# Stacked attention, feed-forward and normalisation layers over a batch of sixteen sequences

A Trainium2 kernel in raw Bass, and a series of changes to it. Each change is traced through the code, then its result is given.

The kernel runs three stages, `layer0`, `layer1` and `layers23`, each as one block with a program per engine. In `layer1` eight rounds of 32 units (16 heads by two batch entries) flow through scores, maximum, exponential, normalisation, transposition, the product with the values and the product with `wo`, every stage from the exponential on lagging the scores by a fixed number of steps. Operands of its large products are split into a rounded F32R part and a remainder, and sums of cross products recover the precision. Its semaphores made by `event` carry a credit of one round given by the sync engine, and `at(i, k)` turns a round and a unit into the awaited count. Ring buffers such as `prob` (four slots), `pT` and `aT` (two slots each) are reused once the count of their last reader is reached.

## The inputs

The reference program's inputs, by name, type and shape:

~~~text
x: float32 [16, 128, 256]
ctx_2048: float32 [16, 128, 256]
mask_1x1xSxS2_fc1: float32 [1, 1, 128, 128]
mask_Bx1xSxS2_ff1: float32 [16, 1, 128, 128]
L0_xattn_ln1_s: float32 [256]
L0_xattn_ln1_b: float32 [256]
L0_xattn_w_qkv: float32 [256, 768]
L0_xattn_b_qkv: float32 [768]
L0_xattn_w_ao: float32 [256, 256]
L0_xattn_b_ao: float32 [256]
L0_xattn_ln2_s: float32 [256]
L0_xattn_ln2_b: float32 [256]
L0_xattn_w_q: float32 [256, 256]
L0_xattn_b_q: float32 [256]
L0_xattn_w_kv: float32 [256, 512]
L0_xattn_b_kv: float32 [512]
L0_xattn_w_co: float32 [256, 256]
L0_xattn_b_co: float32 [256]
L0_xattn_ln3_s: float32 [256]
L0_xattn_ln3_b: float32 [256]
L0_xattn_w1: float32 [256, 1024]
L0_xattn_b1: float32 [1024]
L0_xattn_w2: float32 [1024, 256]
L0_xattn_b2: float32 [256]
L1_xattn_Wqkv0: float32 [3072, 128]
L1_xattn_Wqkv1: float32 [3072, 128]
L1_xattn_Winj0: float32 [3072, 128]
L1_xattn_Winj1: float32 [3072, 128]
L1_xattn_Wo: float32 [128, 1024]
L1_xattn_bo: float32 [128]
L1_xattn_r_w_bias: float32 [16, 64]
L2_xattn_Wq: float32 [16, 128]
L2_xattn_bq: float32 [16]
L2_xattn_Wk: float32 [16, 128]
L2_xattn_bk: float32 [16]
L2_xattn_Wv: float32 [128, 128]
L2_xattn_bv: float32 [128]
L3_xattn_theta_w: float32 [64, 128]
L3_xattn_theta_b: float32 [64]
L3_xattn_phi_w: float32 [64, 128]
L3_xattn_phi_b: float32 [64]
L3_xattn_g_w: float32 [64, 128]
L3_xattn_g_b: float32 [64]
L3_xattn_w_w: float32 [128, 64]
L3_xattn_w_b: float32 [128]
L3_xattn_bn_gamma: float32 [128]
L3_xattn_bn_beta: float32 [128]
L3_xattn_bn_mean: float32 [128]
L3_xattn_bn_var: float32 [128]
~~~

## The kernel

This version passes the check below. Parts that the changes do not touch are left out, as marked.

~~~python
from contextlib import ExitStack
import numpy as np
import concourse.bass as bass
from concourse import mybir
F32 = mybir.dt.float32
F32R = mybir.dt.float32r
ALU = mybir.AluOpType
ACT = mybir.ActivationFunctionType
AX = mybir.AxisListType
P = 128
B = 16
D = 256
G = 4
ROUNDS = B // G
EPS = 1e-5
H0, HD0 = 16, 16
QUAD = 4
F0 = 1024
H1, HD1 = 16, 64
NQ = H1 * HD1
BANK = 512
class Event:
    def __init__(self, ctx, nc, name, per, unit=1, credit=1):
        self.sem = ctx.enter_context(nc.semaphore(name))
        self.per, self.unit, self.credit = per * unit, unit, credit
    def at(self, i, k=0):
        return self.sem, (i + 1) * self.per + (k + 1) * self.unit
# ... lines 28 to 35 left out
    def psum(self, name):
        return self.banks[self.place[name][0]]
# ... lines 38 to 50 left out
COLS = {}
# ... lines 52 to 56 left out
NCOLS = sum(n for _, n in COLS.values())
ROWS = {n: k * D for k, n in enumerate(("bv0", "bao", "bcv", "bco", "b2", "bvpg"))}
def program(nc, x, ctx_in, ctxT, smask, cmask, cols_in, rows_in, wqkv_in, wao_in, wq_in, wkv_in, wco_in,
            w1_in, w2_in, wz_in, wi_in, wo_in, wqk2_in, wvpg_in, theta_in, ww_in, out, dbg=None, phases="ABC"):
    with ExitStack() as ctx:
        def sb(name, shape, c=ctx):
            return c.enter_context(nc.sbuf_tensor(name, shape, F32))
        psum = ctx.enter_context(nc.psum_tensor("psum", [P, 8, BANK], F32))
# ... lines 65 to 70 left out
        wz0_raw, wz1_raw, wi0_raw = (raw_place.enter_context(nc.sbuf_tensor(n, [P, 3 * NQ], F32)) for n in (
            "wz0_raw", "wz1_raw", "wi0_raw"))
        l1_weights_in = ctx.enter_context(nc.semaphore("l1_weights_in"))
# ... lines 74 to 79 left out
        wzl0, wzl1, wil0 = (ctx.enter_context(nc.sbuf_tensor(n, [P, 3 * NQ], F32R)) for n in (
# ... lines 81 to 85 left out
        if dbg is not None:
            s_dbg = ctx.enter_context(nc.semaphore("s_dbg"))
# ... lines 88 to 90 left out
                def _(sp):
                    sp.dma_start(dbg.rearrange("b p d -> p b d"), xs[:, :, :]).then_inc(s_dbg, 16)
                    sp.wait_ge(s_dbg, 16)
def layer0(nc, v):
# ... lines 95 to 97 left out
    NB = 2
    TOK = NB * P
    R0 = B // NB
    U = NB * H0 // QUAD
    STEPS = 2 * U
    RE, RT, RK = 4, 2, 4
    L_E, L_T, L_P, L_V, LEAD_K = 1, 3, 4, 5, 2
    VSTEP = P + HD0
    with ExitStack() as ctx:
        def sb(name, shape):
            return ctx.enter_context(nc.sbuf_tensor(name, shape, F32))
        def sem(name):
            return ctx.enter_context(nc.semaphore(name))
        events = []
        def event(name, per, unit=1, credit=1):
            e = Event(ctx, nc, name, per, unit, credit)
            events.append(e)
            return e
# ... lines 116 to 188 left out
        BESIDE = {0: [("T2", -3)], 1: [("f0", -3)], 2: [("T0", 0), ("f1", -3)], 3: [("q", 0)], 4: [("k", 0)],
# ... lines 190 to 192 left out
        BODIES = R0 + 3
        LIKE = 5
# ... lines 195 to 214 left out
        def at(event, j, g, s):
            w = unit(j, g, s)
            return event.at(w[3], w[4]) if w else None
# ... lines 218 to 224 left out
        def _(sp):
            for e in events:
                sp.nop().then_inc(e.sem, e.credit * e.per)
            def load_x(i):
                sp.dma_start(x_in[:, :, :], v["x"].rearrange("b s d -> s b d")[:, bass.ds(i * NB, NB), :])\
                    .then_inc(input_in.sem, 16)
            def load_ctx(i):
                sp.dma_start(cT[:, :, :], v["ctxT"].rearrange("(c p) t -> p c t", c=2)[:, :, bass.ds(i * TOK, TOK)])\
                    .then_inc(ctxT_in.sem, 16)
            def load_mask(i):
                sp.dma_start(cross_mul[:, :, :], v["cmask"].rearrange("b q k -> q b k")[:, bass.ds(i * NB, NB), :])\
                    .then_inc(cross_mask_in.sem, 16)
            def next_x(i):
                sp.wait_ge(*ln_done[0].at(i - 1))
                sp.wait_ge(*residual_biased[0].at(i - 1))
                load_x(i)
            def next_ctx(i):
                sp.wait_ge(*middle.full("cv", i - 1))
                load_ctx(i)
            def next_mask(i):
                sp.wait_ge(*scores_mul.at(i + 1, U - 1))
                load_mask(i)
            load_x(0)
            sp.dma_start(cols[:, :], v["cols_in"]).then_inc(w_cols, 16)
            sp.dma_start(wqkv[:, :, :], v["wqkv_in"].rearrange("(c p) n -> p c n", p=P)).then_inc(w_qkv, 16)
            sp.dma_start(rows[:, :], v["rows_in"].partition_broadcast(P)).then_inc(w_rows, 16)
            sp.dma_start(self_mul[:, :], v["smask"]).then_inc(w_mask, 16)
            load_ctx(0)
            load_mask(0)
            for w, src, s in ((wkv, "wkv_in", w_kv), (wao, "wao_in", w_ao), (wq, "wq_in", w_q),
                              (wco, "wco_in", w_co), (w1, "w1_in", w_1), (w2, "w2_in", w_2)):
                sp.dma_start(w[:, :, :], v[src].rearrange("(c p) n -> p c n", p=P)).then_inc(s, 16)
            next_x(1)
            next_x(2)
            next_ctx(1)
            for w, src, c in ((wz0_raw, "wz_in", 0), (wz1_raw, "wz_in", 1), (wi0_raw, "wi_in", 0)):
                sp.dma_start(w[:, :], v[src][c * P:(c + 1) * P, :]).then_inc(l1_weights_in, 16)
            with sp.Fori(2, R0 - 1) as j:
                next_mask(j - 1)
                next_x(j + 1)
                next_ctx(j)
            next_mask(R0 - 2)
            next_ctx(R0 - 1)
            next_mask(R0 - 1)
            sp.wait_ge(w_mask, 16)
            sp.wait_ge(l1_weights_in, 48)
# ... lines 271 to 337 left out
        def _(pe):
# ... lines 339 to 342 left out
            def full(name, ins):
                ins.then_inc(banks_of(name).fills(name), 1)
# ... lines 345 to 399 left out
            def scores(a, i, u, ri, n):
# ... lines 401 to 405 left out
                nc.tensor.matmul(score_bank[n % 2], qT[a][:, quad // 2, b * P:(b + 1) * P],
                                 km[:, n % RK, :], start=True, stop=True).then_inc(scores_done.sem, 1)
            def turn(ri, n):
                pe.wait_ge(*probs_done.at(ri, n))
# ... lines 410 to 414 left out
            def times_v(a, i, u, ri, n):
                b, quad = divmod(u, QUAD)
                half, q = divmod(quad, 2)
                pe.wait_ge(*probsT_done.at(ri, n))
                if u == 0:
                    pe.wait_ge(*(middle.out("cv", i) if a else entry.out("v", i)))
                if q == 0:
                    pe.wait_ge(*heads_out.at(ri, n // 2 - 1))
                for h in range(QUAD):
                    j = QUAD * q + h
                    last = nc.tensor.matmul(pv_bank[:, 0:P], vm[a][:, b, half, j * P:(j + 1) * P],
                                            ring_t[:, n % RT, h * P:(h + 1) * P], start=j == 0, stop=j == 7)
                last.then_inc(pv_done.sem, 1)
# ... lines 428 to 451 left out
        def _(act):
# ... lines 453 to 496 left out
            def copy_turned(ri, n):
                act.wait_ge(*turned.at(ri, n))
                act.wait_ge(*pv_done.at(ri, n - RT))
                nc.scalar.copy(ring_t[:, n % RT, :], turn_bank).then_inc(probsT_done.sem, 1)
            def copy_heads(a, i, u, ri, n):
                b, quad = divmod(u, QUAD)
                if u == 1:
                    act.wait_ge(*(post.full("co", i - 1) if a else middle.full("o", i - 1)))
                act.wait_ge(*pv_done.at(ri, n))
                nc.scalar.copy(oT[a][:, quad // 2, b * P:(b + 1) * P], pv_bank[:, 0:P]).then_inc(heads_out.sem, 1)
            def body(j, g):
                for s in range(STEPS):
# ... lines 509 to 516 left out
                    for name, i in beside(j, g, s - 1):
                        if name[0] == "f":
                            gate(i, int(name[1]))
                    w = unit(j, g, s - L_V)
                    if w and w[2] % 2 == 1:
                        copy_heads(*w)
# ... lines 523 to 525 left out
        def _(dve):
# ... lines 527 to 535 left out
            def normalise(i, k, src, turned_before):
                dve.wait_ge(*rstd_done[k].at(i))
                dve.wait_ge(*turned_before)
                for b in range(NB):
                    last = nc.vector.tensor_scalar(ln[k][:, b, :], src[:, b, :], mean_var[:, k, b, 0:1],
                                                   rstd[:, k, b:b + 1], ALU.subtract, ALU.mult)
                last.then_inc(ln_done[k].sem, 1)
            def spread_values(i, name, a, bias, j, g):
# ... lines 544 to 596 left out
            def softmax_step(j, g, s):
# ... lines 598 to 613 left out
                if now:
                    dve.wait_ge(*scores_mul.at(ri, n))
                    nc.vector.tensor_tensor(e, e, add, ALU.add).then_inc(scores_add.sem, 1)
                    dve.wait_ge(*scores_add.at(ri, n))
                    nc.vector.tensor_reduce(neg_max[:, n % RE, :], e, AX.X, ALU.max, negate=True)\
                        .then_inc(max_done.sem, 1)
            def body(j, g):
# ... lines 621 to 657 left out
def layer1(nc, v):
# ... lines 659 to 662 left out
    NB = 2
    R1 = B // NB
    UNITS = H1 * NB
    RE, RT = 4, 2
    L_E, L_T, L_P, L_V, L_O, L_W = 1, 2, 3, 4, 5, 1
    SCALE = HD1 ** -0.5
    with ExitStack() as ctx:
        def sb(name, shape, dt=F32):
            return ctx.enter_context(nc.sbuf_tensor(name, shape, dt))
        def sem(name):
            return ctx.enter_context(nc.semaphore(name))
        events = []
        def event(name, per, unit=1):
            e = Event(ctx, nc, "l1_" + name, per, unit)
            events.append(e)
            return e
        def place(name, shape):
            with nc.sbuf_tensor(name + "_raw", shape, F32) as raw:
                pass
            return raw, sb(name, shape, F32R)
        wi1_raw, wil1 = place("wil1", [P, 3 * NQ])
        wo_raw, wol = place("wol", [P, H1, P])
        wz = [[sb(f"wzh{c}", [P, 3 * NQ], F32R) for c in range(2)], [wzl0, wzl1]]
        wi = [[sb(f"wih{c}", [P, 3 * NQ], F32R) for c in range(2)], [wil0, wil1]]
        wo = [sb("woh", [P, H1, P], F32R), wol]
        zu = [sb(f"zu{p}", [P, 2, 2, NB, P], F32R) for p in ("h", "l")]
        q = [sb(f"q{p}", [P, 2, 2, 2, NB, P], F32R) for p in ("h", "l")]
        k = [sb(f"k{p}", [P, 2, 2, NB, P], F32R) for p in ("h", "l")]
        vs = sb("vs", [P, 2, NB, 2, 4, 2, HD1], F32R)
        plain = sb("plain", [P, RE * BANK + 3 * NB * D])
        prob = plain[:, 0:RE * BANK].rearrange("p (s n) -> p s n", s=RE)
        ub, y, ysq = (plain[:, RE * BANK + j * NB * D:RE * BANK + (j + 1) * NB * D].rearrange(
            "p (b d) -> p b d", b=NB) for j in range(3))
        pT = [sb(f"pT{p}", [P, RT, BANK], F32R) for p in ("h", "l")]
        aT = [sb(f"aT{p}", [P, RT, D], F32R) for p in ("h", "l")]
        neg_max = sb("l1_neg_max", [P, RE, 2])
        z_sum = sb("l1_z_sum", [P, RE, 2])
        z_inv = sb("l1_z_inv", [P, RE, 2])
        var_eps = sb("l1_var_eps", [P, 4])
        rstd = sb("l1_rstd", [P, 4])
        diag = ysq.rearrange("p b (h c) -> p (b h) c", h=2)
        score_bank = [psum[:, j, :] for j in range(2)]
        turn_bank = [psum[:, 2 + j, :] for j in range(2)]
        pv_bank = psum[:, 4, :]
        wo_bank = [psum[:, 7, b * D:(b + 1) * D] for b in range(NB)]
        HALF = 3 * NQ // 2
        parts = [tuple(w[:, h * HALF:(h + 1) * HALF] for w in (hi, lo, raw)) for h in range(2)
                 for hi, lo, raw in ((wz[0][0], wz[1][0], wz0_raw), (wz[0][1], wz[1][1], wz1_raw),
                                     (wi[0][0], wi[1][0], wi0_raw), (wi[0][1], wi[1][1], wi1_raw))]
        wo_parts = [tuple(w[:, g * 8:(g + 1) * 8, :].rearrange("p h o -> p (h o)") for w in (*wo, wo_raw))
                    for g in range(2)]
        wi_in, wo_in = sem("l1_wi_in"), sem("l1_wo_in")
        hi_made, lo_made, wo_hi_made, wo_lo_made = (sem(n) for n in (
            "weights_hi_made", "weights_lo_made", "wo_hi_made", "wo_lo_made"))
        names = ["q0", "k0", "v0b0", "v0b1", "q1", "k1", "q2", "k2", "v1b0", "v1b1", "q3", "k3", "mean", "var",
                 "q4", "k4", "v2b0", "v2b1", "q5", "k5", "inv0", "inv1", "q6", "k6", "v3b0", "v3b1",
# ... lines 719 to 721 left out
        events += work.full_ev + work.out_ev
        work_hi = event("work_hi", len(made))
        u_in = event("u_in", 1, 16)
        zu_hi = event("zu_hi", 2)
        zu_lo = event("zu_lo", 2)
        scores_done = event("scores_done", UNITS)
        max_done = event("max_done", UNITS)
        exp_done = event("exp_done", UNITS)
        z_inv_done = event("z_inv_done", UNITS)
        probs_done = event("probs_done", UNITS)
        turned = event("turned", UNITS)
        pT_hi = event("pT_hi", UNITS)
        pT_lo = event("pT_lo", UNITS)
        pv_done = event("pv_done", UNITS)
        aT_hi = event("aT_hi", UNITS)
        aT_lo = event("aT_lo", UNITS)
        wo_done = event("wo_done", UNITS)
        y_done = event("y_done", 1)
        centred = event("centred", 1)
        squared = event("squared", 1)
        rstd_done = event("rstd_done", 1)
        diagonal = event("diagonal", 1)
        zeroed = sem("l1_zeroed")
        def unit(n):
            n %= UNITS
            return n // 4, n % 4 // 2, n % 2
        def work_at(t):
            s, r = divmod(t, 4)
            nxt = (s + 1) % 8
            if r < 2:
                return "qk"[r] + str(nxt), int(s == 7)
            return (f"v{nxt // 2}b{r - 2}", int(s == 7)) if s % 2 == 1 else (None, 0)
        T_Y, T_MEAN, T_VAR, T_INV, T_ZU = L_O, 10, 11, 18, 26
        def work_to_round(i, t, last):
            n = t - L_W
            name, ahead = work_at(n % UNITS)
            ahead += -1 if n < 0 else 0
            return (name, i + ahead) if name and not (last and ahead == 1) else (None, 0)
        def tile_of(name):
            slot = int(name[1]) % 2
            if name[0] == "q":
                return [[(w[h * HD1:(h + 1) * HD1, slot, h, :, :, :].rearrange("p c b l -> p (c b l)"))
                         for w in q] for h in range(2)]
            if name[0] == "k":
# ... lines 766 to 768 left out
        def work_psum(name):
            ps = work.psum(name)
            return ps if name[0] != "v" else ps.rearrange("p (c f) -> p c f", f=HD1)
        def rounds(eng, body, tail):
            body(0, first=True, last=False)
            with eng.Fori(1, R1 - 1) as i:
                body(i, first=False, last=False)
            body(R1 - 1, first=False, last=True)
            tail(R1)
        block = ctx.enter_context(nc.Block())
        @block.sync
        def _(sp):
            for e in events:
                sp.nop().then_inc(e.sem, e.per)
            def load_u(i):
                sp.dma_start(ub[:, :, :], v["ctx_in"].rearrange("b p d -> p b d")[:, bass.ds(i * NB, NB), :])\
                    .then_inc(u_in.sem, 16)
            load_u(0)
            for h in range(2):
                sp.dma_start(wi1_raw[:, h * HALF:(h + 1) * HALF],
                             v["wi_in"][P:2 * P, h * HALF:(h + 1) * HALF]).then_inc(wi_in, 16)
                sp.wait_ge(wi_in, 16 * (h + 1))
            for half in range(2):
                sp.dma_start(wo_raw[half * HD1:(half + 1) * HD1, :, :], v["wo_in"].rearrange(
                    "(h r) o -> r h o", r=HD1)).then_inc(wo_in, 16)
            with sp.Fori(1, R1) as i:
                sp.wait_ge(*zu_lo.at(i - 1, 1))
                load_u(i)
        @block.gpsimd
        def _(pool):
            def norm(i, n):
                pool.wait_ge(*z_inv_done.at(i, n))
                e = prob[:, n % RE, :].rearrange("p (t c) -> p t c", t=2)
                pool.tensor_tensor(e, e, z_inv[:, n % RE, :].unsqueeze(2).broadcast_to([P, 2, D]), ALU.mult)\
                    .then_inc(probs_done.sem, 1)
            def inverse_std(i, name):
                pool.wait_ge(*work.out(name, i))
                pool.tensor_tensor(rstd[:, :], var_eps[:, :], half_neg[:, 0:4], ALU.pow).then_inc(rstd_done.sem, 1)
            def body(i, first, last):
                for t in range(UNITS):
                    if t >= L_E or not first:
                        norm(i, t - L_E)
                    if t == T_VAR + 1:
                        inverse_std(i, "var")
            def tail(i):
                for t in range(L_E):
                    norm(i, t - L_E)
                inverse_std(i, "k0")
            pool.memset(q[0][:, :, :, :, :, :].bitcast(F32), 0.0).then_inc(zeroed, 1)
            pool.memset(q[1][:, :, :, :, :, :].bitcast(F32), 0.0).then_inc(zeroed, 1)
            for g, (hi, lo, raw) in enumerate(wo_parts):
                pool.wait_ge(wo_hi_made, g + 1)
                pool.tensor_tensor(lo, raw, hi.bitcast(F32), ALU.subtract).then_inc(wo_lo_made, 1)
            rounds(pool, body, tail)
        @block.tensor
        def _(pe):
            mm = nc.tensor.matmul
            def project(i, name):
                ps = work.psum(name)
                pe.wait_ge(*work.free(name, i))
                pe.wait_ge(*zu_lo.at(i, 1))
                for c in range(2):
                    o = ps[:, c * D:(c + 1) * D]
                    for s, w in enumerate((wz, wi)):
                        for wp, xp in ((0, 0), (0, 1), (1, 0)):
                            flags = {"start": (s, wp, xp) == (0, 0, 0), "stop": (s, wp, xp) == (1, 1, 0)}
                            if name[0] in "qk":
                                at = "qk".index(name[0]) * NQ + int(name[1]) * P
                                last = mm(o, w[wp][c][:, at:at + P],
                                          zu[xp][:, s, c, :, :].rearrange("p b l -> p (b l)"), **flags)
                            else:
                                at = 2 * NQ + int(name[1]) * D
                                last = mm(o, zu[xp][:, s, c, int(name[3]), :], w[wp][c][:, at:at + D], **flags)
                last.then_inc(work.fills(name), 1)
            def scores(i, n):
# ... lines 844 to 848 left out
                for qt in range(2):
                    for qp, kp in ((0, 0), (0, 1), (1, 0)):
                        last = mm(score_bank[n % 2][:, qt * D:(qt + 1) * D], q[qp][:, pair % 2, h, qt, b, :],
                                  k[kp][:, pair % 2, :, b, :], start=(qp, kp) == (0, 0), stop=(qp, kp) == (1, 0))
                last.then_inc(scores_done.sem, 1)
# ... lines 854 to 862 left out
            def times_v(i, n):
                pair, h, b = unit(n)
                if n % 8 == 0:
                    pe.wait_ge(*work.out(f"v{pair // 2}b0", i))
                    pe.wait_ge(*work.out(f"v{pair // 2}b1", i))
                pe.wait_ge(*pT_lo.at(i, n))
                pe.wait_ge(*aT_lo.at(i, n - 1))
                for kt in range(2):
                    w = vs[:, pair // 2 % 2, b, kt, 2 * (pair % 2) + h, :, :].rearrange("p s f -> p (s f)")
                    for pp in range(2):
                        last = mm(pv_bank[:, 0:D], w, pT[pp][:, n % RT, kt * D:(kt + 1) * D],
                                  start=(kt, pp) == (0, 0), stop=(kt, pp) == (1, 1))
                last.then_inc(pv_done.sem, 1)
            def times_wo(i, n):
                pair, h, b = unit(n)
                head = 2 * pair + h
                pe.wait_ge(*aT_lo.at(i, n))
                if head == 0:
                    pe.wait_ge(*y_done.at(i))
                for wp, ap in ((0, 0), (0, 1), (1, 0)):
                    last = mm(wo_bank[b], wo[wp][:, head, :], aT[ap][:, n % RT, :],
                              start=(head, b, wp, ap) == (0, 0, 0, 0),
                              stop=head == H1 - 1 and (wp, ap) == (1, 0), skip_group_check=True)
                last.then_inc(wo_done.sem, 1)
            def mean(i, name):
                pe.wait_ge(*work.free(name, i))
                pe.wait_ge(*y_done.at(i))
                mm(work.psum(name), mean_w[:, :], y[:, :, :].rearrange("p b d -> p (b d)"),
                   start=True, stop=True).then_inc(work.fills(name), 1)
            def variance(i, name):
                pe.wait_ge(*work.free(name, i))
                pe.wait_ge(*squared.at(i))
                for j in range(4):
                    last = mm(work.psum(name)[:, j:j + 1], ysq[:, j // 2, j % 2 * P:(j % 2 + 1) * P],
                              mean_w[:, 0:1], start=True, stop=True)
                last.then_inc(work.fills(name), 1)
            def spread(i, name, b):
                pe.wait_ge(*work.free(name, i))
                pe.wait_ge(*diagonal.at(i))
                for j in range(2):
                    last = mm(work.psum(name)[:, j * P:(j + 1) * P], mean_w[:, :],
                              diag[:, 2 * b + j, :], start=True, stop=True)
                last.then_inc(work.fills(name), 1)
            def body(i, first, last):
                for t in range(UNITS):
                    scores(i, t)
                    if t >= L_V or not first:
                        times_v(i, t - L_V)
                    if first and t == L_O:
                        pe.wait_ge(wo_lo_made, len(wo_parts))
                    if t >= L_O or not first:
                        times_wo(i, t - L_O)
                    name, ahead = work_at(t)
                    if name and not (last and ahead):
                        project(i + ahead, name)
                    if t == T_MEAN:
                        mean(i, "mean")
                    if t in (T_INV, T_INV + 1):
                        spread(i, f"inv{t - T_INV}", t - T_INV)
                    if t >= L_T or not first:
                        turn(i, t - L_T)
                    if t == T_VAR:
                        variance(i, "var")
            def tail(i):
                for t in range(L_O):
                    if t < L_V:
                        times_v(i, t - L_V)
                    times_wo(i, t - L_O)
                    if t < L_T:
# ... lines 932 to 937 left out
            for name in names[:4]:
                pe.wait_ge(lo_made, len(parts) // 2 if name in ("q0", "k0") else len(parts))
                project(0, name)
            rounds(pe, body, tail)
        @block.scalar
        def _(act):
            def exponentials(i, n):
                act.wait_ge(*max_done.at(i, n))
                act.wait_ge(*turned.at(i, n - RE))
                for qt in range(2):
                    last = nc.scalar.activation(prob[:, n % RE, qt * D:(qt + 1) * D],
                                                score_bank[n % 2][:, qt * D:(qt + 1) * D], ACT.Exp,
                                                bias=neg_max[:, n % RE, qt:qt + 1],
                                                accum_out=z_sum[:, n % RE, qt:qt + 1])
                last.then_inc(exp_done.sem, 1)
            def round_probs(i, n):
                act.wait_ge(*turned.at(i, n))
                act.wait_ge(*pv_done.at(i, n - RT))
                nc.scalar.copy(pT[0][:, n % RT, :], turn_bank[n % 2]).then_inc(pT_hi.sem, 1)
            def round_heads(i, n):
                act.wait_ge(*pv_done.at(i, n))
                act.wait_ge(*wo_done.at(i, n - RT))
                nc.scalar.copy(aT[0][:, n % RT, :], pv_bank[:, 0:D]).then_inc(aT_hi.sem, 1)
            def round_work(i, name):
                act.wait_ge(*work.full(name, i))
                tile, ps = tile_of(name), work_psum(name)
                if name[0] == "q":
                    for h in range(2):
                        at = slice(h * HD1, (h + 1) * HD1)
                        last = nc.scalar.activation(tile[h][0], ps[at, :], ACT.Identity,
                                                    bias=col("rwb", int(name[1]))[at, :])
                elif name[0] == "k":
                    last = nc.scalar.activation(tile[0], ps, ACT.Identity, scale=SCALE)
                else:
                    last = nc.scalar.copy(tile[0], ps)
                last.then_inc(work_hi.sem, 1)
            def round_z(i):
                if not isinstance(i, int) or i > 0:
                    act.wait_ge(*work.full("k7", i - 1))
                nc.scalar.copy(zu[0][:, 0, :, :, :], xs[:, bass.ds(i * NB, NB), :].rearrange(
                    "p b (c l) -> p c b l", c=2)).then_inc(zu_hi.sem, 1)
            def round_u(i):
                act.wait_ge(*u_in.at(i))
                nc.scalar.copy(zu[0][:, 1, :, :, :], ub[:, :, :].rearrange("p b (c l) -> p c b l", c=2))\
                    .then_inc(zu_hi.sem, 1)
            def body(i, first, last):
                for t in range(UNITS):
                    if t >= L_E or not first:
                        exponentials(i, t - L_E)
                    if t >= L_P or not first:
                        round_probs(i, t - L_P)
                    name, r = work_to_round(i, t, last)
                    if name and (t >= L_W or not first):
                        round_work(r, name)
                    if t >= L_V or not first:
                        round_heads(i, t - L_V)
                    if t == T_ZU and not last:
                        round_z(i + 1)
                    if t == T_ZU + 1 and not last:
                        round_u(i + 1)
            def tail(i):
                for t in range(L_V):
                    if t < L_E:
                        exponentials(i, t - L_E)
                    if t < L_P:
                        round_probs(i, t - L_P)
                    round_heads(i, t - L_V)
            round_z(0)
            act.wait_ge(l1_weights_in, 48)
            for n, (hi, lo, raw) in enumerate(parts):
                if n % 4 == 3:
                    act.wait_ge(wi_in, 16 * (n // 4 + 1))
                nc.scalar.copy(hi, raw).then_inc(hi_made, 1)
                if n == 3:
                    round_u(0)
            act.wait_ge(zeroed, 2)
            for name in names[:4]:
                round_work(0, name)
                if name == "k0":
                    act.wait_ge(wo_in, 32)
                    for hi, lo, raw in wo_parts:
                        nc.scalar.copy(hi, raw).then_inc(wo_hi_made, 1)
            rounds(act, body, tail)
        @block.vector
        def _(dve):
            def maxima(i, n):
                dve.wait_ge(*scores_done.at(i, n))
                dve.wait_ge(*exp_done.at(i, n - RE))
                nc.vector.tensor_reduce(neg_max[:, n % RE, :], score_bank[n % 2].rearrange("p (t c) -> p t c", t=2),
                                        AX.X, ALU.max, negate=True).then_inc(max_done.sem, 1)
            def inverse_sums(i, n):
                dve.wait_ge(*exp_done.at(i, n))
                dve.wait_ge(*probs_done.at(i, n - RE))
                nc.vector.reciprocal(z_inv[:, n % RE, :], z_sum[:, n % RE, :]).then_inc(z_inv_done.sem, 1)
            def rest_probs(i, n):
                dve.wait_ge(*pT_hi.at(i, n))
                nc.vector.tensor_tensor(pT[1][:, n % RT, :], turn_bank[n % 2], pT[0][:, n % RT, :].bitcast(F32),
                                        ALU.subtract).then_inc(pT_lo.sem, 1)
            def rest_heads(i, n):
                dve.wait_ge(*aT_hi.at(i, n))
                nc.vector.tensor_tensor(aT[1][:, n % RT, :], pv_bank[:, 0:D], aT[0][:, n % RT, :].bitcast(F32),
                                        ALU.subtract).then_inc(aT_lo.sem, 1)
            def rest_work(i, name):
                dve.wait_ge(*work_hi.at(i, made.index(name)))
                tile, ps = tile_of(name), work_psum(name)
                if name[0] == "q":
                    for h in range(2):
                        at = slice(h * HD1, (h + 1) * HD1)
                        hi, lo = tile[h]
                        last = nc.vector.scalar_tensor_tensor(
                            out=lo, in0=ps[at, :], scalar=col("rwb", int(name[1]))[at, :], in1=hi.bitcast(F32),
                            op0=ALU.add, op1=ALU.subtract)
                elif name[0] == "k":
                    last = nc.vector.scalar_tensor_tensor(out=tile[1], in0=ps, scalar=SCALE,
                                                          in1=tile[0].bitcast(F32), op0=ALU.mult, op1=ALU.subtract)
                else:
                    last = nc.vector.tensor_tensor(tile[1], ps, tile[0].bitcast(F32), ALU.subtract)
                last.then_inc(work.reads(name), 1)
            def rest_z(i):
                dve.wait_ge(*zu_hi.at(i, 0))
                z = xs[:, bass.ds(i * NB, NB), :].rearrange("p b (c l) -> p c b l", c=2)
                nc.vector.tensor_tensor(zu[1][:, 0, :, :, :], z, zu[0][:, 0, :, :, :].bitcast(F32), ALU.subtract)\
                    .then_inc(zu_lo.sem, 1)
            def rest_u(i):
                dve.wait_ge(*zu_hi.at(i, 1))
                nc.vector.tensor_tensor(zu[1][:, 1, :, :, :], ub[:, :, :].rearrange("p b (c l) -> p c b l", c=2),
                                        zu[0][:, 1, :, :, :].bitcast(F32), ALU.subtract).then_inc(zu_lo.sem, 1)
            def residual(i):
                dve.wait_ge(*wo_done.at(i, -1))
                for b in range(NB):
                    last = nc.vector.scalar_tensor_tensor(
                        out=y[:, b, :], in0=wo_bank[b], scalar=col("bo"),
                        in1=xs[:, bass.ds((i - 1) * NB + b, 1), :].rearrange("p a d -> p (a d)"),
                        op0=ALU.add, op1=ALU.add)
                last.then_inc(y_done.sem, 1)
            def centre(i, name):
                dve.wait_ge(*work.full(name, i))
                yy = y[:, :, :].rearrange("p b d -> p (b d)")
                nc.vector.tensor_tensor(yy, yy, work.psum(name), ALU.subtract)\
                    .then_inc(work.reads(name), 1)
                dve.wait_ge(*work.out(name, i))
# ... lines 1079 to 1094 left out
            def body(i, first, last):
                for t in range(UNITS):
                    if t == T_Y:
                        if first:
# ... lines 1099 to 1107 left out
                    if name and (t >= L_W or not first):
                        rest_work(r, name)
                    if t >= L_V or not first:
                        rest_heads(i, t - L_V)
                    if t == T_MEAN:
                        centre(i, "mean")
# ... lines 1114 to 1123 left out
            def tail(i):
                for t in range(L_V):
                    if t < L_E:
                        inverse_sums(i, t - L_E)
                    if t < L_P:
                        rest_probs(i, t - L_P)
                    rest_heads(i, t - L_V)
                residual(i)
                centre(i, "q0")
# ... lines 1133 to 1136 left out
            rest_z(0)
            for n, (hi, lo, raw) in enumerate(parts):
                dve.wait_ge(hi_made, n + 1)
                nc.vector.tensor_tensor(lo, raw, hi.bitcast(F32), ALU.subtract).then_inc(lo_made, 1)
                if n == 3:
                    rest_u(0)
# ... lines 1143 to 1146 left out
def layers23(nc, v):
    (psum, xs, ident, half_neg, col) = (v[n] for n in ("psum", "xs", "ident", "half_neg", "col"))
    DK = 16
    CI = 64
    RE, RT = 4, 2
    with ExitStack() as ctx:
        def sb(name, shape, dt=F32):
            return ctx.enter_context(nc.sbuf_tensor(name, shape, dt))
        def sem(name):
            return ctx.enter_context(nc.semaphore(name))
        events = []
        def event(name, per, unit=1):
            e = Event(ctx, nc, "l2_" + name, per, unit)
            events.append(e)
            return e
# ... lines 1162 to 1175 left out
        prob = sb("l2_prob", [P, RE, BANK])
        pT = sb("l2_pT", [P, RT, BANK])
        x2 = sb("x2", [P, G, D])
        fin = sb("fin", [P, G, D])
# ... lines 1180 to 1183 left out
        turn_bank = [psum[:, 2 + j, :] for j in range(2)]
        pv_bank = [psum[:, 4 + j, 0:D] for j in range(2)]
        names = ["q0", "q1", "k0", "k1"] + [f"w{b}" for b in range(G)] + ["g", "h", "t0", "t1", "y0", "y1"]
        work = Banks(ctx, nc, "l2_work", names, [psum[:, 6 + j, :] for j in range(2)])
# ... lines 1188 to 1208 left out
        def _(sp):
            for e in events:
                sp.nop().then_inc(e.sem, e.per)
            sp.dma_start(wqk[:, :], v["wqk2_in"]).then_inc(weights_in, 16)
            sp.dma_start(wvpg[:, :], v["wvpg_in"]).then_inc(weights_in, 16)
            sp.dma_start(wtheta[:, :], v["theta_in"]).then_inc(weights_in, 16)
            sp.dma_start(ww[:, :], v["ww_in"]).then_inc(weights_in, 16)
            sp.dma_start(bvpg[:, :], v["rows_in"][ROWS["bvpg"]:ROWS["bvpg"] + D].partition_broadcast(P))\
                .then_inc(weights_in, 16)
            def load(i):
                sp.dma_start(cg[:, :, :], v["ctx_in"].rearrange("b p d -> p b d")[:, bass.ds(i * G, G), :])\
                    .then_inc(ctx_in.sem, 16)
            def store(i):
                sp.wait_ge(*final_done.at(i, 1))
                sp.dma_start(v["out"].rearrange("b p d -> p b d")[:, bass.ds(i * G, G), :], fin[:, :, :])\
                    .then_inc(out_written.sem, 16)
            load(0)
            with sp.Fori(1, ROUNDS) as i:
                sp.wait_ge(*work.full("w3", i - 1))
                load(i)
                store(i - 1)
            store(ROUNDS - 1)
            sp.wait_ge(*out_written.at(ROUNDS - 1))
        @block.gpsimd
        def _(pool):
            pool.memset(q2[:, :, :], 0.0).then_inc(zeroed, 1)
            pool.memset(k2[:, :, :], 0.0).then_inc(zeroed, 1)
            pool.memset(gT[:, :, :], 0.0).then_inc(zeroed, 1)
            pool.tensor_scalar(bn[:, 0:1], col("bn_var"), EPS, None, ALU.add).then_inc(bn_step, 1)
            pool.tensor_tensor(bn[:, 3:4], col("w_b"), col("bn_mean"), ALU.subtract).then_inc(bn_step, 1)
            pool.wait_ge(bn_step, 2)
            pool.tensor_tensor(bn[:, 1:2], bn[:, 0:1], half_neg[:, 0:1], ALU.pow).then_inc(bn_step, 1)
            pool.wait_ge(bn_step, 3)
            pool.tensor_tensor(bn[:, 2:3], bn[:, 1:2], col("gamma"), ALU.mult).then_inc(bn_step, 1)
            pool.wait_ge(bn_step, 4)
            pool.tensor_tensor(bn[:, 3:4], bn[:, 3:4], bn[:, 2:3], ALU.mult).then_inc(bn_step, 1)
            pool.wait_ge(bn_step, 5)
            pool.tensor_tensor(bn[:, 3:4], bn[:, 3:4], col("beta"), ALU.add).then_inc(bn_step, 1)
        @block.tensor
        def _(pe):
            mm = nc.tensor.matmul
            def bank(name, i):
                pe.wait_ge(*work.free(name, i))
# ... lines 1252 to 1254 left out
            with pe.Fori(0, ROUNDS) as i:
                pe.wait_ge(*x_copied.at(i))
                for m in range(2):
                    mm(bank(f"q{m}", i)[0:DK, :], wqk[:, 0:DK], two(xg, m), start=True, stop=True)\
                        .then_inc(work.fills(f"q{m}"), 1)
                pe.wait_ge(*ctx_in.at(i))
                for m in range(2):
                    mm(bank(f"k{m}", i)[0:DK, :], wqk[:, DK:2 * DK], two(cg, m), start=True, stop=True)\
                        .then_inc(work.fills(f"k{m}"), 1)
                for b in range(G):
# ... lines 1265 to 1286 left out
                def times_v(b):
                    pe.wait_ge(*probsT_done.at(i, b))
                    pe.wait_ge(*x2_done.at(i, b - 2))
                    for kt in range(2):
                        last = mm(pv_bank[b % 2], vpg[:, b, kt, 0:P], pT[:, b % RT, kt * D:(kt + 1) * D],
                                  start=kt == 0, stop=kt == 1)
                    last.then_inc(pv_done.sem, 1)
# ... lines 1294 to 1332 left out
        def _(act):
            act.wait_ge(zeroed, 3)
            with act.Fori(0, ROUNDS) as i:
                act.wait_ge(*x2_done.at(i - 1, G - 1))
                nc.scalar.copy(xg[:, :, :], xs[:, bass.ds(i * G, G), :]).then_inc(x_copied.sem, 1)
                for name, t, bias in (("q", q2, "bq2"), ("k", k2, "bk2")):
                    for m in range(2):
                        act.wait_ge(*work.full(f"{name}{m}", i))
                        nc.scalar.activation(two(t, m)[0:DK, :], work.psum(f"{name}{m}")[0:DK, :],
                                             ACT.Identity, bias=col(bias, p=DK)).then_inc(work.reads(f"{name}{m}"), 1)
                def exponentials(b):
                    act.wait_ge(*max_done.at(i, b))
                    act.wait_ge(*turned.at(i, b - RE))
                    for qt in range(2):
                        last = nc.scalar.activation(prob[:, b % RE, qt * D:(qt + 1) * D],
                                                    score_bank[b % 2][:, qt * D:(qt + 1) * D], ACT.Exp,
                                                    bias=neg_max[:, b % RE, qt:qt + 1],
                                                    accum_out=z_sum[:, b % RE, qt:qt + 1])
                    last.then_inc(exp_done.sem, 1)
                def turned_out(b):
                    act.wait_ge(*turned.at(i, b))
                    act.wait_ge(*pv_done.at(i, b - RT))
                    nc.scalar.copy(pT[:, b % RT, :], turn_bank[b % 2]).then_inc(probsT_done.sem, 1)
                exponentials(0)
                exponentials(1)
                exponentials(2)
                act.wait_ge(*work.full("g", i))
                nc.scalar.activation(gT[:, :, 0:CI], work.psum("g")[0:CI, 0:G * CI].rearrange(
                    "p (b c) -> p b c", b=G), ACT.Identity, scale=1.0 / D).then_inc(work.reads("g"), 1)
                turned_out(0)
                exponentials(3)
                turned_out(1)
                act.wait_ge(*work.full("h", i))
                nc.scalar.copy(hw[:, :, :].rearrange("p b c -> p (b c)"), work.psum("h")[0:CI, :])\
                    .then_inc(work.reads("h"), 1)
                turned_out(2)
                turned_out(3)
                for m in range(2):
                    act.wait_ge(*work.full(f"t{m}", i))
                    nc.scalar.activation(two(theta, m), work.psum(f"t{m}")[0:CI, :], ACT.Identity,
                                         bias=col("theta_b", p=CI)).then_inc(work.reads(f"t{m}"), 1)
        @block.vector
        def _(dve):
            dve.wait_ge(weights_in, 80)
            dve.wait_ge(bn_step, 6)
            with dve.Fori(0, ROUNDS) as i:
                def maxima(b):
                    dve.wait_ge(*scores_done.at(i, b))
                    dve.wait_ge(*exp_done.at(i, b - RE))
                    nc.vector.tensor_reduce(neg_max[:, b % RE, :], score_bank[b % 2].rearrange(
                        "p (t c) -> p t c", t=2), AX.X, ALU.max, negate=True).then_inc(max_done.sem, 1)
                def values(b):
                    dve.wait_ge(*work.full(f"w{b}", i))
# ... lines 1386 to 1450 left out
def kernel(**inputs):
# ... lines 1452 to 1455 left out
    args = [nc.dram_tensor(n, x.shape, mybir.dt.from_np(x.dtype), kind="ExternalInput").ap()
            for n, x in arrays.items()]
    out = nc.dram_tensor("out", (B, P, D), F32, kind="ExternalOutput").ap()
# ... lines 1459 to 1462 left out
~~~

## The check

Each version is built for the chip and then run in the instruction-level simulator with its race detector on. The run must end, and the outputs must be finite and agree with the reference within bounds. A version can fail by a data race (a PSUM bank conflict among them), a semaphore race, a deadlock, NaN or inf, wrong values, a read of memory that it has not written, or a refusal by the build. The simulator fills memory that was never written with NaN and refuses most reads of bytes that still belong to an earlier tile.

## Change 1, to the kernel above

~~~diff
--- before.py
+++ after.py
@@ -681,10 +681,10 @@
                 pass
             return raw, sb(name, shape, F32R)
         wi1_raw, wil1 = place("wil1", [P, 3 * NQ])
-        wo_raw, wol = place("wol", [P, H1, P])
+        wo_raw, wom = place("wom", [P, H1, P])
         wz = [[sb(f"wzh{c}", [P, 3 * NQ], F32R) for c in range(2)], [wzl0, wzl1]]
         wi = [[sb(f"wih{c}", [P, 3 * NQ], F32R) for c in range(2)], [wil0, wil1]]
-        wo = [sb("woh", [P, H1, P], F32R), wol]
+        wo = [sb("woh", [P, H1, P], F32R), wom]
         zu = [sb(f"zu{p}", [P, 2, 2, NB, P], F32R) for p in ("h", "l")]
         q = [sb(f"q{p}", [P, 2, 2, 2, NB, P], F32R) for p in ("h", "l")]
         k = [sb(f"k{p}", [P, 2, 2, NB, P], F32R) for p in ("h", "l")]
@@ -694,7 +694,7 @@
         ub, y, ysq = (plain[:, RE * BANK + j * NB * D:RE * BANK + (j + 1) * NB * D].rearrange(
             "p (b d) -> p b d", b=NB) for j in range(3))
         pT = [sb(f"pT{p}", [P, RT, BANK], F32R) for p in ("h", "l")]
-        aT = [sb(f"aT{p}", [P, RT, D], F32R) for p in ("h", "l")]
+        aT = [sb(f"aT{p}", [P, RT, D], F32R) for p in ("h", "m")]
         neg_max = sb("l1_neg_max", [P, RE, 2])
         z_sum = sb("l1_z_sum", [P, RE, 2])
         z_inv = sb("l1_z_inv", [P, RE, 2])
@@ -735,6 +735,7 @@
         pv_done = event("pv_done", UNITS)
         aT_hi = event("aT_hi", UNITS)
         aT_lo = event("aT_lo", UNITS)
+        aT_raised = event("aT_raised", UNITS)
         wo_done = event("wo_done", UNITS)
         y_done = event("y_done", 1)
         centred = event("centred", 1)
@@ -818,7 +819,10 @@
             pool.memset(q[1][:, :, :, :, :, :].bitcast(F32), 0.0).then_inc(zeroed, 1)
             for g, (hi, lo, raw) in enumerate(wo_parts):
                 pool.wait_ge(wo_hi_made, g + 1)
-                pool.tensor_tensor(lo, raw, hi.bitcast(F32), ALU.subtract).then_inc(wo_lo_made, 1)
+                pool.tensor_copy(lo[0:HD1, :], hi[0:HD1, :].bitcast(F32)).then_inc(wo_lo_made, 1)
+                pool.tensor_tensor(lo[HD1:P, :], raw[HD1:P, :], hi[HD1:P, :].bitcast(F32), ALU.subtract)\
+                    .then_inc(wo_lo_made, 1)
+                pool.wait_ge(wo_lo_made, 2 * g + 2)
             rounds(pool, body, tail)
         @block.tensor
         def _(pe):
@@ -877,12 +881,13 @@
                 pair, h, b = unit(n)
                 head = 2 * pair + h
                 pe.wait_ge(*aT_lo.at(i, n))
+                pe.wait_ge(*aT_raised.at(i, n))
                 if head == 0:
                     pe.wait_ge(*y_done.at(i))
-                for wp, ap in ((0, 0), (0, 1), (1, 0)):
-                    last = mm(wo_bank[b], wo[wp][:, head, :], aT[ap][:, n % RT, :],
-                              start=(head, b, wp, ap) == (0, 0, 0, 0),
-                              stop=head == H1 - 1 and (wp, ap) == (1, 0), skip_group_check=True)
+                for part in range(2):
+                    last = mm(wo_bank[b], wo[part][:, head, :], aT[part][:, n % RT, :],
+                              start=(head, b, part) == (0, 0, 0),
+                              stop=head == H1 - 1 and part == 1, skip_group_check=True)
                 last.then_inc(wo_done.sem, 1)
             def mean(i, name):
                 pe.wait_ge(*work.free(name, i))
@@ -909,7 +914,7 @@
                     if t >= L_V or not first:
                         times_v(i, t - L_V)
                     if first and t == L_O:
-                        pe.wait_ge(wo_lo_made, len(wo_parts))
+                        pe.wait_ge(wo_lo_made, 2 * len(wo_parts))
                     if t >= L_O or not first:
                         times_wo(i, t - L_O)
                     name, ahead = work_at(t)
@@ -958,6 +963,10 @@
                 act.wait_ge(*pv_done.at(i, n))
                 act.wait_ge(*wo_done.at(i, n - RT))
                 nc.scalar.copy(aT[0][:, n % RT, :], pv_bank[:, 0:D]).then_inc(aT_hi.sem, 1)
+            def raise_heads(i, n):
+                act.wait_ge(*aT_hi.at(i, n))
+                nc.scalar.copy(aT[1][HD1:P, n % RT, :], aT[0][0:HD1, n % RT, :].bitcast(F32))\
+                    .then_inc(aT_raised.sem, 1)
             def round_work(i, name):
                 act.wait_ge(*work.full(name, i))
                 tile, ps = tile_of(name), work_psum(name)
@@ -991,6 +1000,7 @@
                         round_work(r, name)
                     if t >= L_V or not first:
                         round_heads(i, t - L_V)
+                        raise_heads(i, t - L_V)
                     if t == T_ZU and not last:
                         round_z(i + 1)
                     if t == T_ZU + 1 and not last:
@@ -1002,6 +1012,7 @@
                     if t < L_P:
                         round_probs(i, t - L_P)
                     round_heads(i, t - L_V)
+                    raise_heads(i, t - L_V)
             round_z(0)
             act.wait_ge(l1_weights_in, 48)
             for n, (hi, lo, raw) in enumerate(parts):
@@ -1035,8 +1046,8 @@
                                         ALU.subtract).then_inc(pT_lo.sem, 1)
             def rest_heads(i, n):
                 dve.wait_ge(*aT_hi.at(i, n))
-                nc.vector.tensor_tensor(aT[1][:, n % RT, :], pv_bank[:, 0:D], aT[0][:, n % RT, :].bitcast(F32),
-                                        ALU.subtract).then_inc(aT_lo.sem, 1)
+                nc.vector.tensor_tensor(aT[1][0:HD1, n % RT, :], pv_bank[0:HD1, 0:D],
+                                        aT[0][0:HD1, n % RT, :].bitcast(F32), ALU.subtract).then_inc(aT_lo.sem, 1)
             def rest_work(i, name):
                 dve.wait_ge(*work_hi.at(i, made.index(name)))
                 tile, ps = tile_of(name), work_psum(name)
~~~

The change replaces the three products in `times_wo` with two, filling `wo[1]` and `aT[1]` half with one kind of part and half with another, and adds `raise_heads` with `aT_raised`. Two things are to be checked: whether the row halves of `wo[1]` and `aT[1]` pair into the terms the result needs, and whether `raise_heads` writes an `aT[1]` slot only after `times_wo` has finished reading it.

`times_v` lays `w` out as `(s f)`, so rows `0:HD1` of `pv_bank` hold A, the product with the rounded values, and rows `HD1:P` hold B, the product with their remainder. `wo_raw` is loaded once per half, so both halves carry the same weights. Part 0 gives hi·A_hi + hi·B_hi. In part 1 `wo[1]` is hi above and lo below, `aT[1]` is A_lo above and A_hi below, which gives hi·A_lo + lo·A_hi. Every first-order term is there; the rest is second order.

`round_heads(i, n)` waits `wo_done.at(i, n - RT)` ahead of `raise_heads(i, n)` on act. For unit 2 that is 33: the credit of 32 plus unit 0, signalled by its last matmul, and matmuls complete in program order (the Trainium skill, "TensorE: Matmul & The Clock Gate"). Slot 0 is therefore read before it is rewritten.

`aT_raised` gets 28 + 7 × 32 + 4 = 256 increments for 256 units, and `wo_lo_made` reaches the awaited 4.

Verdict: it passes the check.

Result: the version passed the check.

## Change 2, on top of change 1

~~~diff
--- before.py
+++ after.py
@@ -1000,7 +1000,6 @@
                         round_work(r, name)
                     if t >= L_V or not first:
                         round_heads(i, t - L_V)
-                        raise_heads(i, t - L_V)
                     if t == T_ZU and not last:
                         round_z(i + 1)
                     if t == T_ZU + 1 and not last:
~~~

The change removes the call of `raise_heads` from the scalar engine's `body` and leaves the one in `tail`. Two things are to be checked: whether `aT_raised` reaches `aT_raised.at(i, n)` for every unit on which `times_wo` waits, and whether `aT[1][HD1:P]` holds the current unit's raised heads whenever `times_wo` reads it.

`event("aT_raised", UNITS)` has UNITS = 32, so the semaphore starts at a credit of 32 and `aT_raised.at(0, 0)` is 33. `raise_heads` keeps one caller, act's `tail`, which calls it four times after all eight rounds. `times_wo` awaits it for 256 units.

In round 0 at t = 5 the tensor engine issues `scores(0, 5)` and `times_v(0, 1)`, then parks in `times_wo(0, 0)` at 33 with the count at 32. `turn(0, 3)` comes later in that same step. act reaches `round_probs(0, 3)`, which awaits `turned` at 36, and goes no further; dve gets no further than `maxima(0, 6)`, which awaits `scores_done` at 39. The tensor engine waits for act's `tail`, and act's rounds wait for the tensor engine's `turn`: the circle is closed.

`rest_heads` writes only `aT[1][0:HD1, ...]`, so rows `HD1:P` are also unwritten for the first unit. That second fault is not reached, because the wait stands before the matmuls.

Verdict: it deadlocks.

Result: the version deadlocked.

~~~text
DeadlockException: Deadlock detected!
simulate(): machine quiescent with 17 timeline(s) still parked — deadlock:
  core 0 I-11099: parked on SemWait { wait: SyncWait { sync_type: semaphore, id: 176, ant_name: Some("l1_zu_lo"), wait_mode: sem_ge_reg, wait_value: None, wait_reg: Some("SP_tmp_4125") }, receive_overhead_ns: 0 }
  core 0 I-4158: parked on SemWait { wait: SyncWait { sync_type: semaphore, id: 180, ant_name: Some("l1_z_inv_done"), wait_mode: sem_ge_imm, wait_value: Some(38), wait_reg: None }, receive_overhead_ns: 35 }
  core 0 I-4160: parked on DeviceAcquire { device: Engine { engine: Pool, component: WAIT_STAGE }, role: OTHER, parts: DeviceParts { mask: 65535, mode: 0 } }
  core 0 I-4162: parked on DeviceAcquire { device: Engine { engine: Pool, component: WAIT_STAGE }, role: OTHER, parts: DeviceParts { mask: 65535, mode: 0 } }
[cut]
~~~

## Change 3, to the kernel above

~~~diff
--- before.py
+++ after.py
@@ -818,7 +818,10 @@
             pool.memset(q[1][:, :, :, :, :, :].bitcast(F32), 0.0).then_inc(zeroed, 1)
             for g, (hi, lo, raw) in enumerate(wo_parts):
                 pool.wait_ge(wo_hi_made, g + 1)
-                pool.tensor_tensor(lo, raw, hi.bitcast(F32), ALU.subtract).then_inc(wo_lo_made, 1)
+                pool.tensor_copy(lo[0:HD1, :], hi[0:HD1, :].bitcast(F32)).then_inc(wo_lo_made, 1)
+                pool.tensor_tensor(lo[HD1:P, :], raw[HD1:P, :], hi[HD1:P, :].bitcast(F32), ALU.subtract)\
+                    .then_inc(wo_lo_made, 1)
+                pool.wait_ge(wo_lo_made, 2 * g + 2)
             rounds(pool, body, tail)
         @block.tensor
         def _(pe):
~~~

The change makes gpsimd write each `lo` in `wo_parts` as a copy of `hi` in rows `0:HD1` and a difference below, then wait on `wo_lo_made`. Two things are to be checked: whether the tensor engine's wait for `len(wo_parts)`, with its other waits, orders both groups before `times_wo`, and whether the three products in `times_wo` give the right sum from this `wo[1]`.

gpsimd makes two increments per group, and `pool.wait_ge(wo_lo_made, 2 * g + 2)` holds group 1 until the count is 2, so the tensor engine's wait for 2 covers both halves of group 0. Group 1 is first read at unit 16. Its count of 4 is awaited before `norm(0, 0)` raises `probs_done` to 33. `inverse_sums(0, 4)`, one step behind the scores, awaits that 33 in dve's step 5; `rest_heads(0, 16)` in step 20 raises the `aT_lo` that `times_wo(0, 16)` awaits. The order holds.

`times_wo` still runs (0, 0), (0, 1) and (1, 0) over all 128 rows. Rows `0:HD1` carry A, the head from the rounded values; with hi in `wo[1]` they give hi·A_hi + hi·A_lo + hi·A_hi. lo·A_hi is missing and hi·A_hi counts twice. Rows `HD1:P` keep their three proper terms, but these come from the small remainder of v.

The attention term is nearly doubled when `residual` adds it to `xs`, so the outputs are wrong.

Verdict: it gives wrong values.

Result: the version gave wrong values.

~~~text
output 0 (16, 128, 256): relative error 3.540e-02 (under 2e-2 is asked for); farthest at (6, 52, 137): 23.087596893310547 for 39.45268249511719
~~~
